# A change to a kernel

A Trainium2 kernel in raw Bass. Each change is traced through the code before it is run; then its result is given, and at the end why.

## The inputs

The reference program's inputs, by name, type and shape:

~~~text
x: float32 [625, 512]
src: int32 [20625]
dst: int32 [20625]
edge_type_4: int32 [20625]
edge_weight: float32 [20625]
L0_gnn_W_self: float32 [512, 512]
L0_gnn_b_self: float32 [512]
L0_gnn_W_rel: float32 [4, 512, 512]
L0_gnn_b_rel: float32 [4, 512]
L0_gnn_ln1_g: float32 [512]
L0_gnn_ln1_b: float32 [512]
L0_gnn_ln2_g: float32 [512]
L0_gnn_ln2_b: float32 [512]
L0_gnn_W_ffn1: float32 [512, 1024]
L0_gnn_b_ffn1: float32 [1024]
L0_gnn_W_ffn2: float32 [1024, 512]
L0_gnn_b_ffn2: float32 [512]
~~~

## The kernel

This version passes the check below. Parts that the changes do not touch are left out, as marked.

~~~python
from contextlib import ExitStack
import concourse.bass as bass
from concourse import mybir
F32 = mybir.dt.float32
F32R = mybir.dt.float32r
F16 = mybir.dt.float16
I32 = mybir.dt.int32
ALU = mybir.AluOpType
ACT = mybir.ActivationFunctionType
AX = mybir.AxisListType
P = 128
EPS = 1e-5
TO_INTEGER = 1.5 * 2.0 ** 23
def gnn_layer(nc, x, src, dst, etype, ew, W_self, b_self, W_rel, b_rel, ln1_g, ln1_b, ln2_g, ln2_b,
              W1, b1, W2, b2, out):
    N, D = x.shape
    E = src.shape[0]
    R = W_rel.shape[0]
    F = W1.shape[1]
    KD = D // P
    KF = F // P
    NT = 5
    TN = N // NT
    TP = TN + TN % 2
    TR = NT * R
    SPANS = [(0, TN - TN % 16), (TN - TN % 16, TN)]
    ROWS_IN = 16 * len(SPANS)
    EC = E // TN
    ES = 33
    EG = EC // ES
    EK = P
    EW = ES * (EG - 1) + EK
    assert EC * TN == E and EG * ES == EC
    BW = 25
    HB = TN // BW
    NB = NT * HB
    SW = 2
    SL = -(-BW // SW)
    NS = NB * SL
    SLOT_COLS = [(SW * j, min(BW, SW * (j + 1))) for j in range(SL)]
    GROUPS = [[0, 1, 2], [3, 4]]
    NG = len(GROUPS)
    LG = max(len(blocks) for blocks in GROUPS)
    ROW0 = R * N // 2
    K_STEP = SW + 2
    G_STEP = BW + 2
    FAR = 2000
    NF = 4
    assert ROW0 <= 1250 and G_STEP * TR <= 2048 and NS <= 512
    assert TN * NT == N and BW * HB == TN and TR * BW <= 512 and SW % 2 == 0
    SUMS = TN + 1
    OW = SUMS
    UC = 1024
    STAGES = 3
    WRING = 3
    RING = 2
    FG = [(0, 3 * TP), (3 * TP, 2 * TP)]
    UB = 6
    WARM = [10, 3, 2]
    SUM_ROWS = [0, 32, 64]
    BK = SUM_ROWS[-1] + TR
    base = nc.sbuf_base + (-nc.sbuf_base) % 64
    def sb(name, shape, dt, kb):
        return nc.alloc_sbuf_tensor_at(name, shape, dt, offset=base + int(kb * 1024))
# ... lines 65 to 69 left out
    AT = [[sb("AT0_hi", [P, TR, TN], F32R, 132), sb("AT0_lo", [P, TR, TN], F32R, 142)],
          [sb("AT1_hi", [P, TR, TN], F32R, 112), sb("AT1_lo", [P, TR, TN], F32R, 122)]]
    x1 = sb("x1", [P, NT, D], F32, 152)
    bself_bc = sb("bself_bc", [P, D], F32, 162)
    g1_bc = sb("g1_bc", [P, D], F32, 164)
# ... lines 75 to 86 left out
    ident = sb("ident", [P, P], F32, 202.5)
    ones = sb("ones", [P, P], F32, 203)
    small = sb("small", [P, 192], F32, 203.5)
    f_i32 = sb("f_i32", [P, 8], I32, 204.25)
# ... lines 91 to 95 left out
    DF = sb("DF", [P, NF, EW + EW % 2], F16, 64.25)
# ... lines 97 to 140 left out
    gkey = small[:, 129:130]
    vsum = small[:, 132:134]
    wmax = small[0:TN, 136:137]
    pow2 = small[:, 137:138]
    scale = small[:, 138:139]
    vdiff = small[:, 160:161]
    ps = nc.alloc_psum_tensor("ps", [P, 8, 512], F32)
    hT_all = hT[:, :, 0:4 * NT * TN].rearrange("p h (a k c m) -> p h a k c m", a=2, k=2, c=NT)
    ctx = ExitStack()
    with ctx:
        def sem(name):
            return ctx.enter_context(nc.semaphore(name))
# ... lines 153 to 155 left out
        tails = sem("tails")
        x_in = [sem(f"x_in{c}") for c in range(NT)]
        consts_in = sem("consts_in")
        brel_in = sem("brel_in")
# ... lines 160 to 176 left out
        picked = sem("picked")
        keyed = sem("keyed")
        w_pairs = sem("w_pairs")
        viol = sem("viol")
        vcnt = sem("vcnt")
        regs_in = sem("regs_in")
        xrstd = sem("xrstd")
# ... lines 184 to 192 left out
        self_ev = sem("self_ev")
        T_ps = sem("T_ps")
        T_a = sem("T_a")
        T_b = sem("T_b")
# ... lines 197 to 234 left out
        block = ctx.enter_context(nc.Block())
# ... lines 236 to 239 left out
        U_SELF = len(units)
        for r in range(R):
            for k in range(0, KD, 2):
                units.append((W_rel[r].rearrange("(k p) n -> p k n", p=P)[:, k:k + 2, :],
                              wring[:, len(units) % WRING, 0], wring[:, len(units) % WRING, 1]))
        U_REL = len(units)
        for k in range(KD):
            units.append((W1[k * P:(k + 1) * P, :], W1_hi[:, k, :], W1_lo[:, k, :]))
        U_W1 = len(units)
        for k in range(0, KF, 2):
            units.append((W2.rearrange("(k p) n -> p k n", p=P)[:, k:k + 2, :],
                          W2_hi[:, k:k + 2, :], W2_lo[:, k:k + 2, :]))
        NU = len(units)
        def stage_view(u):
            v = stage[u % STAGES][:, :]
            return v if U_REL <= u < U_W1 else v.rearrange("p (k n) -> p k n", k=2)
        def f32(ap):
            return ap.bitcast(F32)
        def group_of(n, g):
            return NG * n + g + 1
        def unit_read(engine, u):
            if u % 2 == 0:
                engine.wait_ge(unit_done, u // 2 + 1)
            elif u < U_SELF:
                engine.wait_ge(self_ps, NT)
            else:
                engine.wait_ge(T_ps, NT * ((u - U_SELF) // 2 + 1))
        LAST = [blocks[-1] for blocks in GROUPS]
        def block_used(engine, b):
            n, i = b // HB, b % HB
            if i in LAST:
                engine.wait_ge(A_ps, group_of(n, LAST.index(i)))
            else:
                engine.wait_ge(blk_used, (HB - NG) * n + i - len([j for j in LAST if j < i]) + 1)
        def A_banks(g):
            return ps[:, NT:NT + len(GROUPS[g]), :]
        def A_bank(i):
            return ps[:, NT + GROUPS[0 if i in GROUPS[0] else 1].index(i), :]
        def h_bank(c):
            return ps[:, NT + c % 2, :]
        def agg_bank(c):
            return ps[:, c % 2, :]
        DEG, TURN = ps[:, 2, :], ps[:, 3, :]
        WSUM = ps[:, 7, 511:512]
        COUNT = ps[:, 7, 504:506]
        F_ps, D_ps, WH_ps = ps[0:EK, NT, 0:NS], ps[0:EK, NT + 1, 0:NS], ps[0:EK, NT + 2, 0:NS]
        LH = (NS + 1) // 2
        WL_ps = [ps[0:EK, NT, NS:NS + LH], ps[0:EK, NT + 1, NS:NS + NS - LH]]
        def U_bank(i):
            return ps[:, [4, 5, 6, 7, 1, 0][i % UB], :]
        def ybank(c):
            return ps[:, [2, 3, 4][c % 3], :]
        @block.sync
        def _(sp):
            def load_x(c):
                for p0, p1 in SPANS:
                    sp.dma_start(x1[p0:p1, c, :], x[c * TN + p0:c * TN + p1, :]).then_inc(x_in[c], 16)
            def load(u):
                if u >= STAGES:
                    sp.wait_ge(w_lo, u - STAGES + 1)
                sp.dma_start(stage_view(u), units[u][0]).then_inc(stage_in[u % STAGES], 16)
            def sums_by_relation(c):
                sp.wait_ge(A_a, group_of(c, NG - 1))
                sp.wait_ge(A_b, group_of(c, NG - 1))
                if c >= 2:
                    sp.wait_ge(agg_ps, c - 1)
                for row, half in zip(SUM_ROWS, (0, 1, 0)):
                    sp.dma_start(f32(sums[row:row + TR, c % 2, :]),
                                 f32(AT[c % 2][half][SUMS:SUMS + 1, :, :])).then_inc(sums_in[c % 2], 16)
            for c in range(3):
                load_x(c)
            load(0)
            for c in range(3, NT):
                load_x(c)
            load(1)
            sp.wait_ge(tails, 1)
            for f, vec, signal in ((1, dst, dst_in), (3, ew.bitcast(I32), w_in), (0, src, src_in), (2, etype, src_in)):
                flat = vec.rearrange("(p e) -> p e", p=TN)
                sp.dma_start(raw[0:TN, f, 0:EC], flat).then_inc(signal, 16)
                sp.dma_start(raw[0:TN - 1, f, EC:EW], flat[1:TN, 0:EW - EC]).then_inc(signal, 16)
            load(2)
            for buf, vec in ((bself_bc, b_self), (g1_bc, ln1_g), (b1_bc, ln1_b)):
                row = vec.rearrange("(a d) -> a d", a=1)
                sp.dma_start(buf[:, :], row.broadcast_to([P, D])).then_inc(consts_in, 16)
            with nc.allow_non_contiguous_dma("bias by partition"):
                sp.dma_start(bf1, b1.rearrange("(f p) -> p f", p=P)).then_inc(consts_in, 16)
            sp.wait_ge(blk_iotas, 3)
            for row in SUM_ROWS:
                for r in range(R):
                    sp.dma_start(brel_raw[row + r * NT:row + (r + 1) * NT, :],
                                 b_rel[r:r + 1, :].broadcast_to([NT, D])).then_inc(brel_in, 16)
            for u in range(STAGES, U_REL):
                load(u)
            sums_by_relation(0)
            for u in range(U_REL, U_REL + STAGES):
                load(u)
            for c in range(1, NT):
                sums_by_relation(c)
            for u in range(U_REL + STAGES, NU):
                load(u)
            sp.wait_ge(agg_ps, NT)
            for c in range(NT):
                for p0, p1 in SPANS:
                    sp.dma_start(x_again[p0:p1, c, :], x[c * TN + p0:c * TN + p1, :]).then_inc(late_in, 16)
            for buf, vec in ((g2_bc, ln2_g), (b2_bc, ln2_b), (bf2_bc, b2)):
                row = vec.rearrange("(a d) -> a d", a=1)
                sp.dma_start(buf[:, :], row.broadcast_to([P, D])).then_inc(late_in, 16)
            for c in range(NT):
                sp.wait_ge(y_out, c + 1)
                for p0, p1 in SPANS:
                    sp.dma_start(out[c * TN + p0:c * TN + p1, :], ybuf[p0:p1, c % 2, :]).then_inc(out_done[c % 2], 16)
            for i in range(2):
                sp.wait_ge(out_done[i], ROWS_IN * len(range(i, NT, 2)))
        @block.gpsimd
        def _(pool):
            chain = [0]
            def link(ins):
                chain[0] += 1
                ins.then_inc(pchain, 1)
                pool.wait_ge(pchain, chain[0])
            g = nc.gpsimd
            g.memset(ones[:, :], 1.0).then_inc(blk_iotas, 1)
            g.memset(raw[:, 1, EC:EW], FAR)
            g.memset(raw[:, 0, EC:EW], 0)
            g.memset(raw[:, 2:4, EC:EW], 0).then_inc(tails, 1)
            g.memset(mhalf, -0.5)
            g.memset(f32(sums[:, :, :]), 0.0)
            link(g.memset(ident[:, :], 0.0))
            g.affine_select(out=ident[:, :], in_=ident[:, :], compare_op=ALU.not_equal, fill=1.0, base=0,
                            pattern=[[-1, P]], channel_multiplier=1).then_inc(blk_iotas, 1)
            g.memset(brel_raw[:, :], 0.0).then_inc(blk_iotas, 1)
            g.iota(slot_d[:, :], [[BW, NB], [SW, SL]], base=0, channel_multiplier=0,
                   allow_small_or_imprecise_dtypes=True).then_inc(iotas, 1)
            g.iota(iota_p[:, :], [[1, P]], base=-ROW0, channel_multiplier=0, allow_small_or_imprecise_dtypes=True)
            link(g.memset(wid[:, :], float(SW)))
            g.memset(wid[:, :].rearrange("p (b j) -> p b j", j=SL)[:, :, SL - 1:SL], float(SLOT_COLS[-1][1] - SLOT_COLS[-1][0]))
            link(g.memset(eqp[:, :, :, OW:P], 0.0))
            g.memset(eqp[:, :, :, SUMS:SUMS + 1], 1.0)
            link(g.memset(ghot[:, :], 0.0))
            g.memset(ghot[:, SUMS:SUMS + 1], 1.0)
            g.memset(zeros[:, :], 0.0)
            g.iota(iota_gen[:, :, :], [[G_STEP, TR], [1, BW]], base=0, channel_multiplier=0,
                   allow_small_or_imprecise_dtypes=True)
            g.iota(iota_q[:, :, :], [[K_STEP, TR], [1, SW]], base=0, channel_multiplier=0,
                   allow_small_or_imprecise_dtypes=True).then_inc(iotas, 1)
            pool.wait_ge(xmean, NT)
            link(g.tensor_scalar(var_e, mv[:, :, 1], EPS, None, ALU.add))
            g.tensor_tensor(rstd, var_e, mhalf, ALU.pow).then_inc(xrstd, 1)
            for c in range(NT):
                pool.wait_ge(ln1_v, c + 1)
                g.tensor_scalar(ve1[0:TN, c:c + 1], mv1[0:TN, c, 1:2], EPS, None, ALU.add).then_inc(ln1_s, 1)
                pool.wait_ge(ln1_s, c + 1)
                g.tensor_tensor(rs1[0:TN, c:c + 1], ve1[0:TN, c:c + 1], mhalf[0:TN, 0:1], ALU.pow).then_inc(ln1_r, 1)
            for c in range(NT):
                b = c % 2
                pool.wait_ge(ln2_v, c + 1)
                link(g.tensor_scalar(ve2[0:TN, b:b + 1], mv2[0:TN, b, 1:2], EPS, None, ALU.add))
                g.tensor_tensor(rs2[0:TN, b:b + 1], ve2[0:TN, b:b + 1], mhalf[0:TN, 0:1], ALU.pow).then_inc(ln2_r, 1)
        @block.scalar
        def _(act):
            a = nc.scalar
            def high_part(u):
                act.wait_ge(stage_in[u % STAGES], 16 * (u // STAGES + 1))
                if WRING <= u < U_REL:
                    unit_read(act, u - WRING)
                if u == U_REL:
                    act.wait_ge(A_ps, NT * NG)
                if u == U_W1:
                    act.wait_ge(agg_ps, NT)
                a.copy(units[u][1], stage_view(u)).then_inc(w_hi, 1)
            def h_of(c):
                act.wait_ge(xmean, c + 1)
                a.activation(x1[0:TN, c, :], x1[0:TN, c, :], ACT.Relu,
                             bias=nm[0:TN, c:c + 1]).then_inc(h_act, 1)
            def hT_high(c):
                act.wait_ge(hT_ps, c + 1)
                a.copy(hT_all[:, :, 0, :, c, :],
                       h_bank(c).rearrange("p (h k m) -> p h k m", h=2, k=2)[:, :, :, 0:TN]).then_inc(hT_a, 1)
            def T_high(r, s):
                act.wait_ge(T_ps, NT * r + s + 1)
                if r == 0 and s == 0:
                    act.wait_ge(xrstd, 1)
                a.mul(T_hi[0:TN, r, s, :], ps[0:TN, s, :], rstd[0:TN, s:s + 1]).then_inc(T_a, 1)
            def A_high(n, g):
                act.wait_ge(A_ps, group_of(n, g))
                if n == 1 and g == 0:
                    unit_read(act, U_REL - 2)
                if n >= 2 and g == 0:
                    act.wait_ge(agg_ps, n - 1)
                    act.wait_ge(sums_in[n % 2], 48 * (n // 2))
                i0, nb = GROUPS[g][0], len(GROUPS[g])
                a.copy(AT[n % 2][0][:, :, i0 * BW:(i0 + nb) * BW].rearrange("p q (i d) -> p i q d", i=nb),
                       A_banks(g)[:, :, 0:TR * BW].rearrange("p i (q d) -> p i q d", q=TR)).then_inc(A_a, 1)
            def turn_act(c):
                act.wait_ge(xT_ps, c + 1)
                a.copy(x1T_hi[:, :, c, 0:TN],
                       TURN.rearrange("p (k m) -> p k m", k=KD)[:, :, 0:TN]).then_inc(xT_a, 1)
            act.wait_ge(blk_iotas, 1)
            a.activation(nm1, ones[:, 0:1], ACT.Relu).then_inc(table_in, 1)
            h_of(0)
            h_of(1)
            hT_high(0)
            high_part(0)
            hT_high(1)
            h_of(2)
            h_of(3)
            hT_high(2)
            h_of(4)
            hT_high(3)
            hT_high(4)
            high_part(1)
            act.wait_ge(dst_in, 16 * 2)
            a.copy(DF[0:TN, 1, 0:EW], raw[0:TN, 1, :]).then_inc(dsts, 1)
            high_part(2)
            act.wait_ge(scale_in, 1)
            a.mul(DF[0:TN, 2, 0:EW], raw[0:TN, 3, :].bitcast(F32), scale[0:TN]).then_inc(w_high_in, 1)
            high_part(3)
            act.wait_ge(brel_in, 16 * len(SUM_ROWS) * R)
            a.copy(brel[0:BK, :], brel_raw[0:BK, :]).then_inc(brel_hi, 1)
            high_part(4)
            act.wait_ge(picked, 1)
            a.copy(pairs[0:EK, 2, :, :], WH_ps.unsqueeze(2).broadcast_to([EK, NS, 2])).then_inc(w_pairs, 1)
            for r in range(R):
                if 5 + 2 * r < U_REL:
# ... lines 464 to 488 left out
            for c0, n in FG:
                for f in range(KF):
                    if i == 1:
                        turn_act(3)
                    if i == 5:
                        turn_act(4)
                    act.wait_ge(U_ps, i + 1)
                    if i >= 2:
                        act.wait_ge(U_b, i - 1)
                    a.activation(u32[:, i % 2, 0:n], U_bank(i)[:, 0:n], ACT.Gelu,
                                 bias=bf1[:, f:f + 1]).then_inc(U_g, 1)
# ... lines 500 to 503 left out
        def _(dve):
            v = nc.vector
            chain = [0]
            def link(ins):
                chain[0] += 1
                ins.then_inc(dchain, 1)
                dve.wait_ge(dchain, chain[0])
            def low_part(u):
                dve.wait_ge(w_hi, u + 1)
                v.tensor_tensor(units[u][2], stage_view(u), f32(units[u][1]), ALU.subtract).then_inc(w_lo, 1)
            def row_stats(c):
                dve.wait_ge(x_in[c], ROWS_IN)
                return v.bn_stats(stats[0:TN, c, :], x1[0:TN, c, :])
            def row_mean(c):
                link(row_stats(c))
                link(v.bn_aggr(mv[0:TN, c, :], stats[0:TN, c, :]))
                v.tensor_scalar(nm[0:TN, c:c + 1], mv[0:TN, c, 0:1], -1.0, None, ALU.mult).then_inc(xmean, 1)
            def hT_low(c):
                dve.wait_ge(hT_a, c + 1)
                v.tensor_tensor(hT_all[:, :, 1, :, c, :],
                                h_bank(c).rearrange("p (h k m) -> p h k m", h=2, k=2)[:, :, :, 0:TN],
                                f32(hT_all[:, :, 0, :, c, :]), ALU.subtract).then_inc(hT_b, 1)
# ... lines 526 to 543 left out
            v.tensor_reduce(wmax, raw[0:TN, 3, 0:EC].bitcast(F32), AX.X, ALU.max,
                            apply_absolute_value=True).then_inc(wmax_in, 1)
            low_part(1)
            dve.wait_ge(iotas, 1)
# ... lines 548 to 561 left out
            def self_add(c):
                dve.wait_ge(self_ps, c + 1)
                v.tensor_tensor(x1[0:TN, c, :], ps[0:TN, c, :], x1[0:TN, c, :], ALU.add).then_inc(self_ev, 1)
            self_add(0)
            self_add(1)
# ... lines 567 to 573 left out
            low_part(3)
            v.memset(vsum, 0.0)
            link(v.tensor_tensor(order[0:TN, :], raw[0:TN, 1, 0:EC], raw[0:TN, 1, 1:EC + 1], ALU.is_gt))
            link(v.tensor_reduce(vsum[0:TN, 1:2], order[0:TN, :], AX.X, ALU.add))
            def by_two(ap):
                return ap.unsqueeze(2).broadcast_to([EK, NS, 2])
# ... lines 580 to 588 left out
            for half, s0, s1 in ((0, 0, LH), (1, LH, NS)):
                i = v.tensor_copy(pairs[0:EK, 3, s0:s1, :],
                                  WL_ps[half].unsqueeze(2).broadcast_to([EK, s1 - s0, 2]))
            i.then_inc(keyed, 1)
            def build(b):
                at, z = slice(SL * b, SL * (b + 1)), b % RING
                if b >= RING:
                    block_used(dve, b - RING)
                v.tensor_tensor(eqp[0:EK, z, :, 0:OW].rearrange("e s (n z) -> e s n z", z=2),
                                iota_p[0:EK, 0:OW].rearrange("e (n z) -> e n z", z=2).unsqueeze(1)
                                .broadcast_to([EK, SL, OW // 2, 2]),
                                pairs[0:EK, 0, at, :].unsqueeze(2).broadcast_to([EK, SL, OW // 2, 2]),
                                ALU.is_equal).then_inc(eq_in, 1)
                if b >= 1:
                    dve.wait_ge(blk_in, b)
                v.tensor_tensor(keq[0:EK, :, :, :], iota_q[0:EK, :, :].unsqueeze(1).broadcast_to([EK, SL, TR, SW]),
                                pairs[0:EK, 1, at, :].unsqueeze(2).broadcast_to([EK, SL, TR, SW]),
                                ALU.is_equal).then_inc(key_in, 1)
                dve.wait_ge(key_in, b + 1)
                for part in range(2):
                    i = v.tensor_tensor(kw[0:EK, z, part, :, :, :], keq[0:EK, :, :, :],
                                        pairs[0:EK, 2 + part, at, :].unsqueeze(2).broadcast_to([EK, SL, TR, SW]),
                                        ALU.mult)
                i.then_inc(blk_in, 1)
            def general_fields():
                v.tensor_copy(gfields[0:TN, 0, :], DF[0:TN, 0, 0:EC]).then_inc(gen_f, 1)
                dve.wait_ge(gen_f, 1)
                v.tensor_scalar(gfields[0:TN, 1, :], gfields[0:TN, 0, :], ROW0 - (TN - 1) / 2, 1.0 / TN,
                                ALU.add, ALU.mult).then_inc(gen_f, 1)
                dve.wait_ge(gen_f, 2)
                v.tensor_scalar(gfields[0:TN, 1, :], gfields[0:TN, 1, :], TO_INTEGER, -TO_INTEGER,
                                ALU.add, ALU.add).then_inc(gen_f, 1)
                dve.wait_ge(gen_f, 3)
                v.scalar_tensor_tensor(out=gfields[0:TN, 0, :], in0=gfields[0:TN, 1, :], scalar=float(-TN),
                                       in1=gfields[0:TN, 0, :], op0=ALU.mult, op1=ALU.add).then_inc(gen_f, 1)
                dve.wait_ge(gen_f, 4)
                v.tensor_scalar(gfields[0:TN, 1, :], gfields[0:TN, 1, :], float(G_STEP), None, ALU.mult)
                v.tensor_copy(gfields[0:TN, 2:4, :], DF[0:TN, 2:4, 0:EC])
                v.tensor_copy(gfields[0:TN, 4, :], DF[0:TN, 1, 0:EC]).then_inc(gen_f, 1)
                dve.wait_ge(gen_f, 5)
            def general(n, g):
                for i in GROUPS[g]:
                    b = HB * n + i
                    with dve.Fori(0, EC) as t:
                        v.tensor_copy(gslot[0:TN, :], gfields[0:TN, :, bass.ds(t, 1)].squeeze(2)).then_inc(gen_m, 1)
                        dve.wait_ge(gen_m, t * 5 + (b * EC * 5 + 1))
                        v.tensor_scalar(gkey[0:TN], gslot[0:TN, 4:5], float(b * BW), -1.0,
                                        ALU.subtract, ALU.max).then_inc(gen_m, 1)
                        dve.wait_ge(gen_m, t * 5 + (b * EC * 5 + 2))
                        v.tensor_scalar(gkey[0:TN], gkey[0:TN], float(BW), None, ALU.min).then_inc(gen_m, 1)
                        dve.wait_ge(gen_m, t * 5 + (b * EC * 5 + 3))
                        v.tensor_tensor(gkey[0:TN], gkey[0:TN], gslot[0:TN, 1:2], ALU.add).then_inc(gen_m, 1)
                        v.tensor_scalar(ghot[0:TN, 0:OW], iota_p[0:TN, 0:OW], gslot[0:TN, 0:1], None,
                                        ALU.is_equal).then_inc(gen_m, 1)
                        dve.wait_ge(gen_m, t * 5 + (b * EC * 5 + 5))
                        for part in range(2):
                            v.tensor_scalar(gw[0:TN, part, :], ghot[0:TN, :], gslot[0:TN, 2 + part:3 + part],
                                            None, ALU.mult)
                        v.tensor_scalar(gkeys[0:TN, :, :], iota_gen[0:TN, :, :], gkey[0:TN], None,
                                        ALU.is_equal).then_inc(gen_in, 1)
                        dve.wait_ge(gen_used, t + (b * EC + 1))
            def A_low(n, g):
                dve.wait_ge(A_a, group_of(n, g))
                if n == 1 and g == 0:
                    unit_read(dve, U_REL - 1)
                i0, nb = GROUPS[g][0], len(GROUPS[g])
                cols = slice(i0 * BW, (i0 + nb) * BW)
                hi, lo = AT[n % 2]
                v.tensor_tensor(lo[:, :, cols].rearrange("p q (i d) -> p i q d", i=nb),
                                A_banks(g)[:, :, 0:TR * BW].rearrange("p i (q d) -> p i q d", q=TR),
                                f32(hi[:, :, cols]).rearrange("p q (i d) -> p i q d", i=nb),
                                ALU.subtract).then_inc(A_b, 1)
            def T_low(r, s):
                dve.wait_ge(T_a, NT * r + s + 1)
                v.scalar_tensor_tensor(out=T_lo[0:TN, r, s, :], in0=ps[0:TN, s, :], scalar=rstd[0:TN, s:s + 1],
                                       in1=f32(T_hi[0:TN, r, s, :]), op0=ALU.mult,
                                       op1=ALU.subtract).then_inc(T_b, 1)
            def self_bias(c):
                dve.wait_ge(self_ev, c + 1)
                dve.wait_ge(consts_in, 16 * 4)
                dve.wait_ge(xrstd, 1)
                link(v.scalar_tensor_tensor(out=x1[0:TN, c, :], in0=x1[0:TN, c, :], scalar=rstd[0:TN, c:c + 1],
                                            in1=bself_bc[0:TN, :], op0=ALU.mult, op1=ALU.add))
            def ln1_sum(c):
                dve.wait_ge(deg_ps, c + 1)
                v.tensor_scalar(rdeg[0:TN, c:c + 1], DEG[0:TN, 0:1], scale[0:TN], None, ALU.max).then_inc(deg_m, 1)
                dve.wait_ge(deg_m, c + 1)
                v.reciprocal(rdeg[0:TN, c:c + 1], rdeg[0:TN, c:c + 1]).then_inc(deg_ev, 1)
                dve.wait_ge(agg_ps, c + 1)
                dve.wait_ge(deg_ev, c + 1)
                v.scalar_tensor_tensor(out=x1[0:TN, c, :], in0=agg_bank(c)[0:TN], scalar=rdeg[0:TN, c:c + 1],
                                       in1=x1[0:TN, c, :], op0=ALU.mult, op1=ALU.add).then_inc(agg_ev, 1)
            def ln1_stats(c):
                dve.wait_ge(agg_ev, c + 1)
                v.bn_stats(st1[0:TN], x1[0:TN, c, :]).then_inc(ln1_t, 1)
                dve.wait_ge(ln1_t, c + 1)
                v.bn_aggr(mv1[0:TN, c, :], st1[0:TN]).then_inc(ln1_v, 1)
            def ln1_apply(c):
                row = x1[0:TN, c, :]
                dve.wait_ge(ln1_v, c + 1)
                v.scalar_tensor_tensor(out=row, in0=row, scalar=mv1[0:TN, c, 0:1], in1=g1_bc[0:TN, :],
                                       op0=ALU.subtract, op1=ALU.mult).then_inc(ln1_c, 1)
                dve.wait_ge(ln1_c, c + 1)
                dve.wait_ge(ln1_r, c + 1)
                v.scalar_tensor_tensor(out=row, in0=row, scalar=rs1[0:TN, c:c + 1], in1=b1_bc[0:TN, :],
                                       op0=ALU.mult, op1=ALU.add).then_inc(x1_in, 1)
            def turn_low(c):
                dve.wait_ge(xT_a, c + 1)
                v.tensor_tensor(x1T_lo[:, :, c, 0:TN],
                                TURN.rearrange("p (k m) -> p k m", k=KD)[:, :, 0:TN],
                                f32(x1T_hi[:, :, c, 0:TN]), ALU.subtract).then_inc(xT_b, 1)
            dve.wait_ge(iotas, 2)
            dve.wait_ge(w_pairs, 1)
            dve.wait_ge(keyed, 1)
            build(0)
            link(v.tensor_tensor(inside[0:EK, :], drt[0:EK, :], wid[0:EK, :], ALU.is_lt))
            link(v.scalar_tensor_tensor(out=inside[0:EK, :], in0=drt[0:EK, :], scalar=0.0, in1=inside[0:EK, :],
                                        op0=ALU.is_ge, op1=ALU.mult))
            v.tensor_reduce(vsum[0:EK, 0:1], inside[0:EK, :], AX.X, ALU.add).then_inc(viol, 1)
            low_part(4)
            for t in range(NT):
                T_low(0, t)
            build(1)
            dve.wait_ge(vcnt, 1)
            link(v.tensor_scalar(vdiff, COUNT[:, 0:1], -1.0, float(E), ALU.mult, ALU.add))
            v.scalar_tensor_tensor(out=f_i32[:, 0:1], in0=vdiff, scalar=0.0, in1=COUNT[:, 1:2], op0=ALU.max,
                                   op1=ALU.add).then_inc(regs_in, 1)
            dve.wait_ge(brel_hi, 1)
            v.tensor_tensor(brel[SUM_ROWS[2]:BK, :], brel_raw[SUM_ROWS[2]:BK, :], f32(brel[SUM_ROWS[2]:BK, :]),
                            ALU.subtract).then_inc(brel_lo, 1)
            dve.wait_ge(regs_in, 1)
            flag = dve.value_load(f_i32[0:1, 0:1], min_val=0, max_val=1 << 20)
            def stages(general_path):
                def block(b):
                    n, i = b // HB, b % HB
                    if not general_path:
                        build(b)
                    elif i in LAST:
                        general(n, LAST.index(i))
                block(2)
                low_part(5)
                self_bias(0)
                block(3)
                low_part(6)
                A_low(0, 0)
                for t in range(NT):
                    T_low(1, t)
                block(4)
                low_part(7)
                self_bias(1)
                self_bias(2)
                block(5)
                low_part(8)
                A_low(0, 1)
                for t in range(NT):
                    T_low(2, t)
                block(6)
                low_part(9)
                self_bias(3)
                block(7)
                block(8)
                self_bias(4)
                for t in range(NT):
                    T_low(3, t)
                A_low(1, 0)
                block(9)
                block(10)
                A_low(1, 1)
                block(11)
                block(12)
                block(13)
                ln1_sum(0)
                A_low(2, 0)
                block(14)
                block(15)
                A_low(2, 1)
                ln1_stats(0)
                block(16)
                block(17)
                ln1_apply(0)
                block(18)
                ln1_sum(1)
                A_low(3, 0)
                block(19)
                block(20)
                A_low(3, 1)
                ln1_stats(1)
                block(21)
                turn_low(0)
                block(22)
                block(23)
                f32pad = [f32(t[:, :, :, TN:TP]) for t in (x1T_hi, x1T_lo)]
                v.memset(f32pad[0], 0.0)
                v.memset(f32pad[1], 0.0).then_inc(xpad, 1)
                ln1_sum(2)
                A_low(4, 0)
                block(24)
            links = chain[0]
            with dve.If(flag > 0):
                block_used(dve, 1)
                general_fields()
                stages(True)
            chain[0] = links
            with dve.Else():
                stages(False)
            ln1_apply(1)
            ln1_stats(2)
            A_low(4, 1)
            ln1_apply(2)
            ln1_sum(3)
            low_part(U_REL)
            turn_low(1)
            low_part(U_REL + 1)
            ln1_stats(3)
            low_part(U_REL + 2)
            ln1_apply(3)
            low_part(U_REL + 3)
            turn_low(2)
            def add_late_rows(c):
                dve.wait_ge(late_in, ROWS_IN * NT + 16 * 3)
                dve.wait_ge(xT_ps, c + 1)
                v.tensor_tensor(x_again[0:TN, c, :], x_again[0:TN, c, :], b2_bc[0:TN, :], ALU.add)
                v.tensor_tensor(x1[0:TN, c, :], x1[0:TN, c, :], bf2_bc[0:TN, :], ALU.add).then_inc(x1b, 1)
            ln1_sum(4)
            ln1_stats(4)
            turn_low(3)
            ln1_apply(4)
            i = 0
            for c0, n in FG:
                for f in range(KF):
                    if i == 5:
                        turn_low(4)
                    dve.wait_ge(U_g, i + 1)
                    uh = u_hi[:, f, :, :].rearrange("p c m -> p (c m)")[:, c0:c0 + n]
                    ul = u_lo[:, f, :, :].rearrange("p c m -> p (c m)")[:, c0:c0 + n]
                    v.tensor_copy(uh, u32[:, i % 2, 0:n]).then_inc(U_a, 1)
                    dve.wait_ge(U_a, i + 1)
                    v.tensor_tensor(ul, u32[:, i % 2, 0:n], f32(uh), ALU.subtract).then_inc(U_b, 1)
                    if 2 <= i <= KF // 2 + 1:
                        low_part(U_W1 + i - 2)
                    if i > KF and i <= KF + NT:
                        add_late_rows(i - KF - 1)
                    i += 1
            for c in range(NT):
                b = c % 2
                dve.wait_ge(Y_ps, c + 1)
                dve.wait_ge(x1b, c + 1)
                link(v.tensor_tensor(t2buf[0:TN, b, :], ybank(c)[0:TN], x1[0:TN, c, :], ALU.add))
                link(v.bn_stats(st2[0:TN, b, :], t2buf[0:TN, b, :]))
                v.bn_aggr(mv2[0:TN, b, :], st2[0:TN, b, :]).then_inc(ln2_v, 1)
                dve.wait_ge(ln2_v, c + 1)
                v.scalar_tensor_tensor(out=t2buf[0:TN, b, :], in0=t2buf[0:TN, b, :], scalar=mv2[0:TN, b, 0:1],
                                       in1=g2_bc[0:TN, :], op0=ALU.subtract, op1=ALU.mult).then_inc(y_g, 1)
# ... lines 842 to 848 left out
        def _(pe):
            def mm(o, l, r, start, stop=False):
                return nc.tensor.matmul(o, l, r, start=start, stop=stop, skip_group_check=True)
            def turn_h(c):
                pe.wait_ge(h_act, c + 1)
                if c >= 2:
                    pe.wait_ge(hT_b, c - 1)
                for k in range(KD):
                    i = nc.tensor.transpose(h_bank(c)[:, k * P:k * P + TN], x1[0:TN, c, k * P:(k + 1) * P],
                                            ident[0:TN, 0:TN])
                i.then_inc(hT_ps, 1)
            def product_hi(u, s):
# ... lines 861 to 869 left out
                for k in range(2):
                    mm(ps[0:TN, s, :], hT_all[:, half, 0, k, s, :], w[:, 0, k, :], half == 0 and k == 0)
                if u == 0:
                    pe.wait_ge(hT_b, s + 1)
                for k in range(2):
                    mm(ps[0:TN, s, :], hT_all[:, half, 1, k, s, :], w[:, 0, k, :], False)
            def product_lo(u, s):
                half, w = u % 2, wring[:, u % WRING, :, :, :]
                if s == 0:
                    pe.wait_ge(w_lo, u + 1)
                for k in range(2):
                    i = mm(ps[0:TN, s, :], hT_all[:, half, 0, k, s, :], w[:, 1, k, :], False, half == 1 and k == 1)
                return i
            def unit_product(u, s):
                product_hi(u, s)
                return product_lo(u, s)
            def dummies(n):
                for _ in range(n):
                    mm(ps[:, 7, 0:P], ones[:, :], ones[:, :], True, True)
            def build(b):
                i = b % HB
                if i in GROUPS[0]:
                    if b >= HB:
                        pe.wait_ge(A_b, group_of(b // HB - 1, NG - 1))
                else:
                    pe.wait_ge(A_b, group_of(b // HB, 0))
                pe.wait_ge(blk_in, b + 1)
                o = A_bank(i)[:, 0:TR * BW].rearrange("p (q d) -> p q d", q=TR)
                for j in range(SL):
                    lo, hi = SLOT_COLS[j]
                    for part in range(2):
                        last = mm(o[:, :, lo:hi], eqp[0:EK, b % RING, j, :], kw[0:EK, b % RING, part, j, :, 0:hi - lo],
                                  j == 0 and part == 0, j == SL - 1 and part == 1)
                if i in LAST:
                    last.then_inc(A_ps, 1)
                else:
                    last.then_inc(blk_used, 1)
            def general_tile(i, start):
                o = A_bank(i)[:, 0:TR * BW].rearrange("p (q d) -> p q d", q=TR)
                mm(o, gw[0:TN, 0, :], gkeys[0:TN, :, :], start)
                return mm(o, gw[0:TN, 1, :], gkeys[0:TN, :, :], False)
            def general(n, g):
                if (n, g) == (0, 1) or n >= 1:
                    pe.wait_ge(A_b, group_of(n, g) - 1)
                for i in GROUPS[g]:
                    b = HB * n + i
                    pe.wait_ge(gen_in, b * EC + 1)
                    general_tile(i, True).then_inc(gen_used, 1)
                    with pe.Fori(1, EC) as t:
                        pe.wait_ge(gen_in, t + (b * EC + 1))
                        general_tile(i, False).then_inc(gen_used, 1)
                mm(A_bank(GROUPS[g][-1])[0:64, 0:2], zeros[:, :], zeros[:, 0:2], False, True).then_inc(A_ps, 1)
            def turn_x1(c):
                pe.wait_ge(x1_in, c + 1)
                if c >= 1:
                    pe.wait_ge(xT_b, c)
                for k in range(KD):
                    i = nc.tensor.transpose(TURN[:, k * P:k * P + TN], x1[0:TN, c, k * P:(k + 1) * P],
                                            ident[0:TN, 0:TN])
                i.then_inc(xT_ps, 1)
            def aggregate_hi(c, pairs):
                o = agg_bank(c)[0:TN]
                for q in pairs:
# ... lines 933 to 939 left out
                    w = AT[c % 2][0][0:TN, q, :]
                    mm(o, w, T_hi[0:TN, r, s, :], q == 0)
                    mm(o, w, T_lo[0:TN, r, s, :], False)
            def aggregate_lo(c, pairs):
                o = agg_bank(c)[0:TN]
                for q in pairs:
                    r, s = q // NT, q % NT
                    if q == 0:
                        pe.wait_ge(A_b, group_of(c, NG - 1))
                    i = mm(o, AT[c % 2][1][0:TN, q, :], T_hi[0:TN, r, s, :], False, q == TR - 1)
                return i
            def biases(c):
                if c == 0:
                    pe.wait_ge(brel_lo, 1)
                pe.wait_ge(sums_in[c % 2], 48 * (c // 2 + 1))
                if c >= 1:
                    pe.wait_ge(deg_ev, c)
                w = sums[0:BK, c % 2, :]
                mm(agg_bank(c)[0:TN], w, brel[0:BK, :], False)
                mm(DEG[0:TN, 0:2], w, sum_ones[0:BK, :], True, True).then_inc(deg_ps, 1)
            def cols_of(t, k, c0, n):
                return t[:, k, :, :].rearrange("p c m -> p (c m)")[:, c0:c0 + n]
            pe.wait_ge(blk_iotas, 1)
            dummies(WARM[0])
            pe.wait_ge(blk_iotas, 2)
            turn_h(0)
            turn_h(1)
            dummies(WARM[1])
            product_hi(0, 0)
            turn_h(2)
            dummies(WARM[2])
            product_hi(0, 1)
            product_lo(0, 0)
            turn_h(3)
            product_lo(0, 1)
            unit_product(0, 2)
            turn_h(4)
            unit_product(0, 3)
            unit_product(0, 4).then_inc(unit_done, 1)
            unit_product(1, 0).then_inc(self_ps, 1)
            unit_product(1, 1).then_inc(self_ps, 1)
            pe.wait_ge(wmax_in, 1)
            mm(WSUM, ones[0:TN, :], wmax, True, True).then_inc(wsum_ps, 1)
            unit_product(1, 2).then_inc(self_ps, 1)
            unit_product(1, 3).then_inc(self_ps, 1)
            unit_product(1, 4).then_inc(self_ps, 1)
            def relation_half(u):
                for s in range(NT):
                    i = unit_product(u, s)
                    if u % 2:
                        i.then_inc(T_ps, 1)
                if u % 2 == 0:
                    i.then_inc(unit_done, 1)
            def pick(o, f, s0, s1):
                for g in range(EG):
                    i = mm(o, DF[0:TN, f, ES * g:ES * g + EK], chosen[0:TN, g, s0:s1], g == 0, g == EG - 1)
                return i
            for s in range(3):
                unit_product(2, s)
            pe.wait_ge(hT_b, NT)
            pe.wait_ge(choice, 1)
            pe.wait_ge(dsts, 1)
            pe.wait_ge(srcs, 1)
            pick(F_ps, 0, 0, NS)
            pick(D_ps, 1, 0, NS)
            pe.wait_ge(w_low_in, 1)
            pick(WH_ps, 2, 0, NS)
            pick(WL_ps[0], 3, 0, LH)
            pick(WL_ps[1], 3, LH, NS).then_inc(picked, 1)
            unit_product(2, 3)
            unit_product(2, 4).then_inc(unit_done, 1)
            relation_half(3)
            pe.wait_ge(keyed, 1)
            pe.wait_ge(w_pairs, 1)
            build(0)
            pe.wait_ge(viol, 1)
            mm(COUNT, ones[:, :], vsum, True, True).then_inc(vcnt, 1)
            relation_half(4)
            build(1)
            pe.wait_ge(regs_in, 1)
            flag = pe.value_load(f_i32[0:1, 0:1], min_val=0, max_val=1 << 20)
            def stages(general_path):
                def block(b):
                    n, i = b // HB, b % HB
                    if not general_path:
                        build(b)
                    elif i in LAST:
                        general(n, LAST.index(i))
                block(2)
                relation_half(5)
                block(3)
                relation_half(6)
                block(4)
                relation_half(7)
                block(5)
                relation_half(8)
                block(6)
                relation_half(9)
                block(7)
                for c in range(NT):
                    n = c + 1
                    aggregate_hi(c, range(0, 10))
                    if n < NT:
                        block(HB * n + 3)
                    aggregate_hi(c, range(10, 14))
                    if c == 2:
                        turn_x1(0)
                    if c == 4:
                        turn_x1(2)
                    if n < NT:
                        block(HB * n + 4)
                    aggregate_hi(c, range(14, TR))
                    biases(c)
                    if n + 1 < NT:
                        block(HB * (n + 1))
                    aggregate_lo(c, range(0, 7))
                    if n + 1 < NT:
                        block(HB * (n + 1) + 1)
                    aggregate_lo(c, range(7, 14))
                    if n + 1 < NT:
                        block(HB * (n + 1) + 2)
                    aggregate_lo(c, range(14, TR)).then_inc(agg_ps, 1)
                    if c == 3:
                        turn_x1(1)
            with pe.If(flag > 0):
                stages(True)
            with pe.Else():
                stages(False)
            pe.wait_ge(xT_b, 3)
            pe.wait_ge(w_lo, U_W1)
            pe.wait_ge(xpad, 1)
            i = 0
            for g in range(len(FG)):
                c0, n = FG[g]
                if g == 1:
                    pe.wait_ge(xT_b, NT)
                for f in range(KF):
                    if i == 1:
                        turn_x1(3)
                    if i == 5:
                        turn_x1(4)
                    if i == 4 or i == 5:
# ... lines 1082 to 1085 left out
                    for k in range(KD):
                        w = W1_hi[:, k, f * P:(f + 1) * P]
                        mm(o, w, cols_of(x1T_hi, k, c0, n), k == 0)
                        mm(o, w, cols_of(x1T_lo, k, c0, n), False)
                    for k in range(KD):
                        last = mm(o, W1_lo[:, k, f * P:(f + 1) * P], cols_of(x1T_hi, k, c0, n), False, k == KD - 1)
                    last.then_inc(U_ps, 1)
                    i += 1
            pe.wait_ge(w_lo, NU)
            for c in range(NT):
# ... lines 1096 to 1101 left out
                for f in range(KF):
                    uh, ul = u_hi[:, f, c, 0:TN], u_lo[:, f, c, 0:TN]
                    mm(o, uh, W2_hi[:, f, :], f == 0)
                    mm(o, ul, W2_hi[:, f, :], False)
                    last = mm(o, uh, W2_lo[:, f, :], False, f == KF - 1)
                last.then_inc(Y_ps, 1)
_INS = ["x", "src", "dst", "edge_type_4", "edge_weight", "L0_gnn_W_self", "L0_gnn_b_self", "L0_gnn_W_rel",
        "L0_gnn_b_rel", "L0_gnn_ln1_g", "L0_gnn_ln1_b", "L0_gnn_ln2_g", "L0_gnn_ln2_b", "L0_gnn_W_ffn1",
        "L0_gnn_b_ffn1", "L0_gnn_W_ffn2", "L0_gnn_b_ffn2"]
def kernel(**inputs):
# ... lines 1112 to 1116 left out
    for name in _INS:
        a = np.ascontiguousarray(inputs[name])
        arrays[f"in_{name}"] = a
        args.append(nc.dram_tensor(f"in_{name}", a.shape, mybir.dt.from_np(a.dtype), kind="ExternalInput").ap())
    shape = inputs["x"].shape
    args.append(nc.dram_tensor("out_0", shape, F32, kind="ExternalOutput").ap())
# ... lines 1123 to 1126 left out
~~~

## The check

Each version is built for the chip and then run in the instruction-level simulator with its race detector on. The run must end, and the outputs must be finite and agree with the reference within bounds. A version can fail by a data race, a semaphore race, a deadlock, NaN or inf, wrong values, a read of memory that it has not written, or a refusal by the build. The simulator fills memory that was never written with NaN and refuses most reads of bytes that still belong to an earlier tile.

## Change 1, to the kernel above

~~~diff
--- before.py
+++ after.py
@@ -292,8 +292,8 @@
         @block.sync
         def _(sp):
             def load_x(c):
-                for p0, p1 in SPANS:
-                    sp.dma_start(x1[p0:p1, c, :], x[c * TN + p0:c * TN + p1, :]).then_inc(x_in[c], 16)
+                p0, p1 = SPANS[0]
+                sp.dma_start(x1[p0:p1, c, :], x[c * TN + p0:c * TN + p1, :]).then_inc(x_in[c], 16)
             def load(u):
                 if u >= STAGES:
                     sp.wait_ge(w_lo, u - STAGES + 1)
@@ -398,6 +398,9 @@
         @block.scalar
         def _(act):
             a = nc.scalar
+            p0, p1 = SPANS[1]
+            for c in range(NT):
+                act.dma_start(x1[p0:p1, c, :], x[c * TN + p0:c * TN + p1, :]).then_inc(x_in[c], 16)
             def high_part(u):
                 act.wait_ge(stage_in[u % STAGES], 16 * (u // STAGES + 1))
                 if WRING <= u < U_REL:
@@ -698,17 +701,14 @@
                                 TURN.rearrange("p (k m) -> p k m", k=KD)[:, :, 0:TN],
                                 f32(x1T_hi[:, :, c, 0:TN]), ALU.subtract).then_inc(xT_b, 1)
             dve.wait_ge(iotas, 2)
-            dve.wait_ge(w_pairs, 1)
-            dve.wait_ge(keyed, 1)
-            build(0)
             link(v.tensor_tensor(inside[0:EK, :], drt[0:EK, :], wid[0:EK, :], ALU.is_lt))
             link(v.scalar_tensor_tensor(out=inside[0:EK, :], in0=drt[0:EK, :], scalar=0.0, in1=inside[0:EK, :],
                                         op0=ALU.is_ge, op1=ALU.mult))
             v.tensor_reduce(vsum[0:EK, 0:1], inside[0:EK, :], AX.X, ALU.add).then_inc(viol, 1)
+            dve.wait_ge(w_pairs, 1)
+            dve.wait_ge(keyed, 1)
+            build(0)
             low_part(4)
-            for t in range(NT):
-                T_low(0, t)
-            build(1)
             dve.wait_ge(vcnt, 1)
             link(v.tensor_scalar(vdiff, COUNT[:, 0:1], -1.0, float(E), ALU.mult, ALU.add))
             v.scalar_tensor_tensor(out=f_i32[:, 0:1], in0=vdiff, scalar=0.0, in1=COUNT[:, 1:2], op0=ALU.max,
@@ -716,6 +716,8 @@
             dve.wait_ge(brel_hi, 1)
             v.tensor_tensor(brel[SUM_ROWS[2]:BK, :], brel_raw[SUM_ROWS[2]:BK, :], f32(brel[SUM_ROWS[2]:BK, :]),
                             ALU.subtract).then_inc(brel_lo, 1)
+            for t in range(NT):
+                T_low(0, t)
             dve.wait_ge(regs_in, 1)
             flag = dve.value_load(f_i32[0:1, 0:1], min_val=0, max_val=1 << 20)
             def stages(general_path):
@@ -725,6 +727,7 @@
                         build(b)
                     elif i in LAST:
                         general(n, LAST.index(i))
+                block(1)
                 block(2)
                 low_part(5)
                 self_bias(0)
@@ -785,7 +788,7 @@
                 block(24)
             links = chain[0]
             with dve.If(flag > 0):
-                block_used(dve, 1)
+                block_used(dve, 0)
                 general_fields()
                 stages(True)
             chain[0] = links
@@ -1008,14 +1011,14 @@
             pick(WL_ps[1], 3, LH, NS).then_inc(picked, 1)
             unit_product(2, 3)
             unit_product(2, 4).then_inc(unit_done, 1)
-            relation_half(3)
-            pe.wait_ge(keyed, 1)
-            pe.wait_ge(w_pairs, 1)
+            for s in range(NT):
+                unit_product(3, s).then_inc(T_ps, 1)
+                if s == 3:
+                    pe.wait_ge(viol, 1)
+                    pe.wait_ge(w_pairs, 1)
+                    mm(COUNT, ones[:, :], vsum, True, True).then_inc(vcnt, 1)
             build(0)
-            pe.wait_ge(viol, 1)
-            mm(COUNT, ones[:, :], vsum, True, True).then_inc(vcnt, 1)
             relation_half(4)
-            build(1)
             pe.wait_ge(regs_in, 1)
             flag = pe.value_load(f_i32[0:1, 0:1], min_val=0, max_val=1 << 20)
             def stages(general_path):
@@ -1025,6 +1028,7 @@
                         build(b)
                     elif i in LAST:
                         general(n, LAST.index(i))
+                block(1)
                 block(2)
                 relation_half(5)
                 block(3)
~~~

### Trace

1. The hunks, in order.
 - SP `load_x` issues only `SPANS[0]`.
 - ACT issues `SPANS[1]` for five values of c into `x1`, on `x_in[c]`.
 - DVE computes `inside` and `viol` before the waits on `w_pairs` and `keyed` and before `build(0)`. `T_low(0, t)` moves behind the `brel` subtraction. `build(1)` moves into `stages`.
 - DVE's general branch waits `block_used(dve, 0)`.
 - PE opens `relation_half(3)` into a loop. The COUNT matmul (bank 7) sits after s = 3, with waits on `viol` and `w_pairs`. The `keyed` wait is dropped, and `build(1)` moves into `stages`.

2. Sizes. `NT = 5`, `BW = 25`, `HB = TN // BW`. The block calls reach 24 and `block(HB * n + 3)` must match DVE's blocks 8 and 9, so HB = 5, TN = 125, NB = 25, SL = 13, NS = 325, LH = 163. SPANS are (0,112) and (112,125), and ROWS_IN is 32.

3. Is the split load complete? For each c, SP writes rows 0 to 111 with 16, and ACT writes rows 112 to 124 with 16. `dve.wait_ge(x_in[c], ROWS_IN)` needs 32, which is both full increments, so a partial count from one queue cannot meet it. The Trainium skill's DMA page warns that two DMAs sharing a semaphore can mix early engine completions. That warning bites when a wait asks for less than the sum, and here nothing waits for 16. The next user of `x_in` would be another load, and there is none: `x_again` uses `late_in`. The destinations are disjoint rows. `h_of` on ACT waits `xmean`, which follows DVE's wait. A DMA from ACT is HWDGE, with both sides in DRAM or SBUF and the same dtype, so the operand is legal. The five DMAs stand first on ACT's queue and wait on nothing.

4. Does `inside` read ready data? `wid` is written by pool before the second `iotas` increment, and `dve.wait_ge(iotas, 2)` remains in front. `drt` is produced in left-out lines, around 580 to 588; their links are not visible, so its same-engine ordering cannot be read off directly. What is visible is that DVE issues the `pairs[0:EK, 3, ...]` copies after those lines, and that the removed distance held `keyed` and `build(0)`. Nothing printed shows an unlinked write of `drt`. This remains a residue. The two `link` calls order `inside` into its own later readers. `vsum` was zeroed and column 1 was reduced under `link` earlier, so column 0 is free to write.

5. Can PE's new COUNT place deadlock? PE has issued the picks, with `picked` incremented, then products (3,0) to (3,3). It waits `viol`. DVE reaches it after `picked`, the pair copies and the `inside` operations, and none of these needs later PE work. It waits `w_pairs`. ACT reaches that after `high_part(3)`, the `brel` copy and `high_part(4)`. The last needs `unit_read(act, 1)`, that is `self_ps` of 5, already given, and the load of unit 4, which needs `w_lo` of 2. `low_part(3)`, which product (3,0) wants as `w_lo` of 4, stands before the picked work on DVE. No cycle arises.

6. Bank 7 under COUNT. `WH_ps` is bank 7, columns 0 to 324, read by ACT; `w_pairs` is on that very copy, and PE waits it before COUNT. WSUM, column 511, feeds the scale in left-out lines; `scale_in` is waited by ACT before `w_high_in`, earlier on ACT's queue than the `w_pairs` copy. `start=True` clears the bits of bank 7 only, where no group is open. After COUNT, PE writes bank 4 (product (3,4)), bank 5 (`build(0)`) and banks 0 to 4 (relation 4). DVE reads COUNT after `vcnt` and gives `regs_in` on the operation that consumes it last. The next bank 7 write is block 2, or the general tile of block 2, both behind PE's `regs_in` wait. No conflict.

7. Does the lost `keyed` wait expose bank 5? `build(0)` overwrites `F_ps` and `WL_ps[0]`, which DVE reads. PE's `build(0)` keeps `pe.wait_ge(blk_in, b + 1)`, and DVE gives that increment only after `dve.wait_ge(keyed, 1)`. The ordering is carried through DVE. The same chain covers bank 6 for block 1, which comes later still.

8. Counts for units 3 and 4. `relation_half(3)` was odd: five `T_ps` increments, no `unit_done`. The new loop gives five as well, so `high_part(6)`, whose `unit_read(act, 3)` asks for `T_ps` of 5, is met. COUNT is not the instruction carrying `T_ps`, so no value shifts.

9. Can the moved `T_low(0, t)` block PE? DVE now needs `vcnt` and `brel_hi` first. `vcnt` comes from PE before product (3,4); `brel_hi` comes from ACT before `high_part(4)`. PE's relation 4 wants `w_lo` of 5, and `low_part(4)` stays before DVE's `vcnt` wait. The waits of `product_hi` on the T banks are left out; if they ask for `T_b`, DVE reaches those increments without needing relation 4. Then T_low waits only `T_a`, from ACT's partly hidden sequence, which is unchanged. `regs_in` was issued before T_low. This closes.

10. Block order. DVE: build 0, then 1, 2, 3 and so on. Build 1 has z = 1 and no `block_used`, and waits `blk_in` of 1 after build 0. Build 2 waits `blk_used` of 1, from PE build 0. Build 3 waits `blk_used` of 2, from PE build 1. PE runs block 1, then block 2 giving `A_ps` of 1, then relation 5. `key_in` reaches b + 1 in the same order. Middle: build 7 asks `block_used(5)`, `blk_used` of 3*1 + 0 + 1 = 4, met by blocks 0, 1, 3, 5. Last: build 24 asks for block 22, the end of group 0 of n = 4, thus `A_ps` of 2*4 + 0 + 1 = 9. Unchanged arithmetic.

11. The general path. `block_used(dve, 0)` asks `blk_used` of 1, given by the only normal block. The old argument 1 would have asked for 2, which would never arrive, so the edit matches. `block(1)` has i = 1, not in LAST = [2, 4], so neither engine emits anything. `general(0, 0)` restarts banks 5, 6 and 7 with `start=True`, PE in order behind `build(0)`. `chain[0] = links` sits as before, and the moved link calls keep the total.

12. Weighing. No step produced a fault. The riskiest new access is COUNT written into bank 7 among the products, closed by `pe.wait_ge(w_pairs, 1)` before it and PE's `regs_in` wait after it; the early `build(0)` is closed by `blk_in`. What remains is the unseen `drt` link and the semaphore shared by two issuing queues. The forecast is that the version passes.

Verdict before the run: it passes the check (chance of passing: 83 in 100).

### Result

The version passed the check.

## Why change 1 passed

A near version failed with a data race:

~~~text
PsumBankConflict: PSUM bank conflict (core 0): PE WRITE(ps) and the earlier Activation READ(ps) both use PSUM bank 7, partitions 0-31, and nothing orders them: the earlier instruction is Activation instruction #25 and engine PE is only synchronized with Activation instructions through #22.
Prior Instruction I-356 : ACT TensorCopy wait:S[picked]>=1 out=[dt.float16@pairs_67_set+1300:[[2600, 128], [1, 650]]] in=[dt.float32@ps_set+3584:[[4096, 128], [1, 325], [0, 2]]]  update:S[w_pairs]++1
[cut]
~~~

From that version to this one:

~~~diff
--- before.py
+++ after.py
@@ -1016,7 +1016,6 @@
                 if s == 3:
                     pe.wait_ge(viol, 1)
+                    pe.wait_ge(w_pairs, 1)
                     mm(COUNT, ones[:, :], vsum, True, True).then_inc(vcnt, 1)
-            pe.wait_ge(keyed, 1)
-            pe.wait_ge(w_pairs, 1)
             build(0)
             relation_half(4)
~~~

The easiest place to break is COUNT, now issued inside the unit 3 loop. `COUNT = ps[:, 7, 504:506]` shares bank 7 with `WH_ps`, the ACT source for `pairs[0:EK, 2, :, :]`; `pe.wait_ge(w_pairs, 1)` stands directly before the COUNT matmul and covers that read.

The near version had both waits only after COUNT. Its message names ACT I-356, `wait:S[picked]>=1`, input `ps_set+3584` (7 × 512, so bank 7), update `w_pairs`, and says that PE is synchronized with ACT only through #22 while the read is #25. The PE writer is cut from the message; in the printed code COUNT is the only PE write to bank 7 between the picks and the near version's `w_pairs` wait, since the unit 3 products write banks 0 to 4. Waiting for `viol` did not help, because this change makes DVE compute `viol` before its own `dve.wait_ge(w_pairs, 1)`. In the original kernel, PE waited for `w_pairs` before `build(0)`, ahead of COUNT.

Different columns give no protection: the PSUM skill page says that two engines on one bank and quadrant collide even at disjoint columns, and the message applies the same rule by bank.

Dropping PE's `keyed` wait is sound: `build(0)` in PE still waits for `blk_in`, which DVE gives only after `dve.wait_ge(keyed, 1)`.

On a chip. No chip run of this version is shown, and a pass in the simulator leaves that open.

The trace in hindsight. The forecast was right. Step 6 decided it by closing COUNT against the ACT copy with the `w_pairs` wait; step 7 closed the dropped `keyed` wait. The recount agrees: NS = 25 × 13 = 325, as the message prints; `T_ps` 5 for unit 3; `blk_used` 1, 2 and 4 for builds 2, 3 and 7; `A_ps` 9 for build 24. Step 4 left the `drt` link open, step 6 relied on unseen readers of WSUM, and step 9 on unseen waits in `product_hi`. The pass settles these for the simulated run only; which branch it took is not printed, so step 11 rests on code alone.

To carry over. When a matmul is moved earlier into a PSUM bank that another engine still reads, check that a wait covering that read precedes the new place, even if the columns differ. Check too whether a semaphore that once implied that read still does after the other engine's work is reordered.
